# A change to a kernel

A Trainium2 kernel in Tile for eight cores. Each change is traced through the code before it is run; then its result is given, and at the end why.

## The inputs

From the reference program:

~~~python
kernel_name = 'mk_adj_resnorm_d2_adj_256_227f5c'
def setup_float32(seed: int = 0):
    np.random.seed(seed)
    _w = jnp.asarray
    def _rec_inputs():
        import jax
        import jax.numpy as jnp
        _gk = jax.random.key(0)
        x = -0.0003929 + 0.9999 * jax.random.normal(jax.random.fold_in(_gk, 1), (8, 2048, 256), jnp.float32)
        _w = (1.0 + jnp.arange(2048, dtype=jnp.float32)) ** -0.5
        _w = _w / _w.mean()
        _pij = jnp.clip(0.00195312 * _w[:, None] * _w[None, :], 0.0, 1.0)
        _a = jax.random.uniform(jax.random.fold_in(_gk, 2), (2048, 2048)) < _pij
        _a = jnp.logical_or(_a, jnp.swapaxes(_a, -1, -2))
        _a = jnp.logical_or(_a, jnp.eye(2048, dtype=bool))
        _af = _a.astype(jnp.float32)
        _af = _af * jax.random.uniform(jax.random.fold_in(_gk, 3), (2048, 2048), jnp.float32, 0.05, 1)
        adj = _af
        return x, adj
    x, adj = _rec_inputs()
    def _L0_gnn_setup():
        import jax, jax.numpy as jnp
        import numpy as np
        EPS = 1e-05
        def _batchnorm(x, gamma, beta):
            mu = jnp.mean(x, axis=0)
            var = jnp.var(x, axis=0)
            return (x - mu) * jax.lax.rsqrt(var + EPS) * gamma + beta
        key = jax.random.key(0)
        ks = jax.random.split(key, 4)
        b, n, d, h, o = (32, 2048, 256, 512, 256)
        features = jax.random.normal(ks[0], (b, n, d), dtype=jnp.float32)
        A = jax.random.uniform(ks[1], (n, n), dtype=jnp.float32)
        lim1 = float(np.sqrt(6.0 / (d + h)))
        W1 = jax.random.uniform(ks[2], (h, d), minval=-lim1, maxval=lim1, dtype=jnp.float32)
        b1 = jnp.zeros((h,), jnp.float32)
        lim2 = float(np.sqrt(6.0 / (h + o)))
        W2 = jax.random.uniform(ks[3], (o, h), minval=-lim2, maxval=lim2, dtype=jnp.float32)
        b2 = jnp.zeros((o,), jnp.float32)
        g1 = jnp.ones((h,), jnp.float32)
        be1 = jnp.zeros((h,), jnp.float32)
        g2 = jnp.ones((o,), jnp.float32)
        be2 = jnp.zeros((o,), jnp.float32)
        return {'features': features, 'A': A, 'W1': W1, 'b1': b1, 'g1': g1, 'be1': be1, 'W2': W2, 'b2': b2, 'g2': g2, 'be2': be2}
    _L0_gnn_all = _L0_gnn_setup()
    _L0_gnn_in = {k: v for k, v in _L0_gnn_all.items() if k in ('W1', 'b1', 'g1', 'be1', 'W2', 'b2', 'g2', 'be2', )}
    del _L0_gnn_all
    def _L1_gnn_setup():
        import jax, jax.numpy as jnp
        import numpy as np
        B, N, IN_DIM, OUT_DIM, H = (2, 4096, 256, 256, 4)
        HEAD_DIM = OUT_DIM // H
        EDGE_P = 0.01
        key = jax.random.key(0)
        k1, k2, k3 = jax.random.split(key, 3)
        h = jax.random.normal(k1, (B, N, IN_DIM), dtype=jnp.float32)
        W = jax.random.normal(k2, (IN_DIM, 3 * OUT_DIM), dtype=jnp.float32) / np.sqrt(IN_DIM)
        adj = (jax.random.uniform(k3, (N, N)) < EDGE_P).astype(jnp.float32)
        adj = jnp.maximum(adj, jnp.eye(N, dtype=jnp.float32))
        return {'h': h, 'W': W, 'adj': adj}
    _L1_gnn_all = _L1_gnn_setup()
    _L1_gnn_in = {k: v for k, v in _L1_gnn_all.items() if k in ('W', )}
    del _L1_gnn_all
    return {
        "x": x,
        "adj": adj,
        "L0_gnn_W1": _L0_gnn_in["W1"],
        "L0_gnn_b1": _L0_gnn_in["b1"],
        "L0_gnn_g1": _L0_gnn_in["g1"],
        "L0_gnn_be1": _L0_gnn_in["be1"],
        "L0_gnn_W2": _L0_gnn_in["W2"],
        "L0_gnn_b2": _L0_gnn_in["b2"],
        "L0_gnn_g2": _L0_gnn_in["g2"],
        "L0_gnn_be2": _L0_gnn_in["be2"],
        "L1_gnn_W": _L1_gnn_in["W"],
    }
def setup_inputs():
    return {k: jnp.asarray(v).astype(jnp.bfloat16) for k, v in setup_float32(0).items()}
~~~

## The kernel

This version passes the check below.

~~~python
import concourse.bass as bass
from concourse import mybir
FP = mybir.dt.float32
BF = mybir.dt.bfloat16
AF = mybir.ActivationFunctionType
ALU = mybir.AluOpType
AX = mybir.AxisListType
GROUPS = [list(range(8))]
EPS = 1e-5
N = 2048
D = 256
NT = 16
def input_shard_spec():
    return {}
def bc(ap, axis, shape):
    return ap.unsqueeze(axis).to_broadcast(shape)
def after(tc, inst, other, why):
    tc.add_manual_dep(inst.ins, other.ins.name,
                      mybir.DependencyInfo(mybir.DependencyClass.Sync, mybir.DependencyReason.DATA), reason=why)
def kernel(tc, ins, outs):
    nc = tc.nc
    V, S, G, T, SY = nc.vector, nc.scalar, nc.gpsimd, nc.tensor, nc.sync
    x, adj, out = ins["x"], ins["adj"], outs[0]
    W1, W2, W = ins["L0_gnn_W1"], ins["L0_gnn_W2"], ins["L1_gnn_W"]
    cpool = tc.alloc_tile_pool(name="const", bufs=1)
    early = tc.alloc_tile_pool(name="early", bufs=1)
    S.preload_act_table_set("natural_log_exp_and_others")
    pid = SY.partition_id()
    vpid = V.partition_id()
    sh = [early.tile([128, N], BF, name=f"sh{s}") for s in range(2)]
    adjv = adj.rearrange("(p r s) m -> p r s m", r=8, s=2)
    for s in range(2):
        SY.dma_start(out=sh[s][:], in_=adjv[:, bass.ds(pid, 1), s, :].rearrange("p r m -> p (r m)"))
    xb, xlds = [], []
    for b in range(8):
        t = early.tile([128, NT, D], BF, name=f"x{b}")
        xlds.append(SY.dma_start(out=t[:], in_=x[b].rearrange("(p t) d -> p t d", t=NT)))
        xb.append(t)
        if b == 1:
            xown = cpool.tile([128, 8, 2, D], BF, name="xown")
            xv = x.rearrange("b (p r s) d -> p b r (s d)", r=8, s=2)
            lown = SY.dma_start(out=xown[:].rearrange("p b s d -> p b (s d)"),
                                in_=xv[:, :, bass.ds(pid, 1), :].rearrange("p b r f -> p b (r f)"))
            xlds.append(lown)
    for i in range(2, len(xlds)):
        after(tc, xlds[i], xlds[i - 2], "few loads in flight")
    idf = cpool.tile([128, 128], FP, name="idf")
    G.memset(idf[:], 1.0)
    G.affine_select(out=idf[:], in_=idf[:], compare_op=ALU.is_equal, fill=0.0, base=0,
                    pattern=[[-1, 128]], channel_multiplier=1)
    ones = cpool.tile([128, 128], BF, name="ones")
    epsc = cpool.tile([128, 1], FP, name="epsc")
    onec = cpool.tile([128, 1], FP, name="onec")
    idb = cpool.tile([128, 128], BF, name="idb")
    sel = {k: cpool.tile([8 * k, k], FP, name=f"sel{k}") for k in (16, 8, 4)}
    def select(k):
        V.tensor_reduce(out=sel[k][:], in_=idf[0:8 * k, 0:8 * k].rearrange("p (r k) -> p k r", k=k), axis=AX.X, op=ALU.add)
    w1n = early.tile([128, 4, D], BF, name="w1n")
    G.dma_start(out=w1n[:], in_=W1.rearrange("(b p) d -> p b d", p=128))
    w2n = early.tile([128, 2, 512], BF, name="w2n")
    G.dma_start(out=w2n[:], in_=W2.rearrange("(b p) h -> p b h", p=128))
    wq = cpool.tile([128, 2, 768], BF, name="wq")
    G.dma_start(out=wq[:], in_=W.rearrange("(k p) c -> p k c", p=128))
    gb1 = cpool.tile([128, 2, 4], BF, name="gb1")
    G.dma_start(out=gb1[:, 0, :], in_=ins["L0_gnn_g1"].rearrange("(b p) -> p b", p=128))
    G.dma_start(out=gb1[:, 1, :], in_=ins["L0_gnn_be1"].rearrange("(b p) -> p b", p=128))
    gb2 = cpool.tile([128, 2, 2], BF, name="gb2")
    G.dma_start(out=gb2[:, 0, :], in_=ins["L0_gnn_g2"].rearrange("(b p) -> p b", p=128))
    G.dma_start(out=gb2[:, 1, :], in_=ins["L0_gnn_be2"].rearrange("(b p) -> p b", p=128))
    mask = cpool.tile([128, NT, 256], BF, name="mask")
    ATs = early.tile([128, NT, 256], BF, name="ATs")
    w1t = early.tile([128, 2, 512], BF, name="w1t")
    w2t = early.tile([128, 4, D], BF, name="w2t")
    st1 = cpool.tile([128, 4, 4, 6], FP, name="st1")
    st2 = cpool.tile([128, 2, 4, 6], FP, name="st2")
    ps1 = tc.alloc_tile_pool(name="ps1", bufs=1, space=bass.MemoryType.PSUM)
    def gather_sum(pl, k, name):
        pt = ps1.tile([k, 128], FP, name=f"{name}_pt", tag="misc", bufs=2)
        T.transpose(pt[:], pl, idf[:])
        mine = cpool.tile([k, 128], FP, name=f"{name}_mine")
        V.tensor_copy(out=mine[:], in_=pt[:])
        every = cpool.tile([8 * k, 128], FP, name=f"{name}_every")
        with tc.collective(replica_groups=GROUPS, shared_outs=[every[:]], sems=1) as cc:
            (recv,) = cc.sems
            inc = cc.remote_dma_broadcast_einops(every[:], mine[:], remote_sem=recv, repeat="R p f -> S (R p) f")
            trig = cc.last_trigger
            cc.wait_inc(recv, inc, acquire=[every[:]])
        tot = ps1.tile([128, k], FP, name=f"{name}_tot", tag="misc", bufs=2)
        T.matmul(tot[:], lhsT=every[:], rhs=sel[k][:], start=True, stop=True)
        return tot, trig
    shv = [sh[s][:].rearrange("q (p t) -> q t p", t=NT) for s in range(2)]
    rr = cpool.tile([128, 2, 2], FP, name="rr")
    dg = cpool.tile([128, 2, 128], FP, name="dg")
    dsum = cpool.tile([128, 2], FP, name="dsum")
    rs = cpool.tile([128, 2], FP, name="rs")
    pl0 = cpool.tile([128, 16], FP, name="pl0")
    cs = ps1.tile([128, 2, 16], FP, name="cs", tag="misc", bufs=2)
    def diag(s):
        V.tensor_tensor(out=dg[:, s, :],
                        in0=sh[s][:].rearrange("q (p r u) -> q u r p", r=8, u=2)[:, s, bass.ds(vpid, 1), :].rearrange("q r p -> q (r p)"),
                        in1=idf[:], op=ALU.mult)
    with tc.manual_schedule(engines={mybir.EngineType.DVE}):
        V.memset(ones[:], 1.0)
        V.memset(epsc[:], EPS)
        V.memset(onec[:], 1.0)
        V.memset(rr[:], 0.0)
        for s in range(2):
            for t in range(NT):
                T.matmul(cs[:, s, t:t + 1], lhsT=shv[s][:, t, :], rhs=ones[:, 0:1], start=True, stop=True)
        S.activation(ATs[:, 0:8, :].rearrange("p a b -> p (a b)"), sh[0][:], AF.Copy, accum_out=rr[:, 0, 0:1])
        S.activation(ATs[:, 0:4, :].rearrange("p a b -> p (a b)"), sh[1][:, 1024:2048], AF.Copy, accum_out=rr[:, 1, 0:1])
        V.tensor_copy(out=idb[:], in_=idf[:])
        select(16)
        diag(0)
        V.tensor_reduce(out=rr[:, 1, 1:2], in_=sh[1][:, 0:1024], axis=AX.X, op=ALU.add)
        diag(1)
        V.tensor_reduce(out=dsum[:], in_=dg[:], axis=AX.X, op=ALU.add)
        V.tensor_reduce(out=pl0[:], in_=cs[:].rearrange("p s t -> p t s"), axis=AX.X, op=ALU.add)
        V.tensor_reduce(out=rs[:], in_=rr[:], axis=AX.X, op=ALU.add)
        V.tensor_tensor(out=rs[:], in0=rs[:], in1=dsum[:], op=ALU.subtract)
        V.tensor_tensor(out=pl0[:, bass.ds(vpid * 2, 2)], in0=pl0[:, bass.ds(vpid * 2, 2)], in1=rs[:], op=ALU.add)
        deg, trig = gather_sum(pl0[:], 16, "deg")
    select(8)
    select(4)
    for ld in xlds[1:3]:
        after(tc, ld, trig, "the exchange goes ahead of the bulk loads")
    dinv = cpool.tile([128, 16], FP, name="dinv")
    S.activation(dinv[:], deg[:], AF.Ln, bias=onec[:])
    S.activation(dinv[:], dinv[:], AF.Exp, scale=-0.5)
    for q in range(4):
        p = ps1.tile([128, 4, 256], BF, name="trp", tag="w", bufs=3)
        for i in range(4):
            for s in range(2):
                T.transpose(p[:, i, s * 128:(s + 1) * 128], shv[s][:, 4 * q + i, :], idb[:])
        (V.tensor_copy if q % 2 == 0 else S.copy)(out=mask[:, 4 * q:4 * q + 4, :], in_=p[:])
    for b in range(4):
        p = ps1.tile([128, 2, 128], BF, name="wtp", tag="w", bufs=3)
        for k in range(2):
            T.transpose(p[:, k, :], w1n[:, b, k * 128:(k + 1) * 128], idb[:])
        S.copy(out=w1t[:, :, b * 128:(b + 1) * 128], in_=p[:])
    for b in range(2):
        p = ps1.tile([128, 4, 128], BF, name="wtp2", tag="w", bufs=3)
        for k in range(4):
            T.transpose(p[:, k, :], w2n[:, b, k * 128:(k + 1) * 128], idb[:])
        S.copy(out=w2t[:, :, b * 128:(b + 1) * 128], in_=p[:])
    for t in range(NT):
        V.tensor_scalar(out=ATs[:, t, :], in0=mask[:, t, :], scalar1=dinv[:, t:t + 1], scalar2=None, op0=ALU.mult)
    down = cpool.tile([128, 2], FP, name="down")
    V.tensor_copy(out=down[:], in_=dinv[:, bass.ds(vpid * 2, 2)])
    dgi = cpool.tile([128, 2, 128], BF, name="dgi")
    for s in range(2):
        V.tensor_scalar(out=dgi[:, s, :], in0=idb[:], scalar1=down[:, s:s + 1], scalar2=None, op0=ALU.mult)
    dbp = ps1.tile([128, 256], FP, name="dbp", tag="misc", bufs=2)
    T.matmul(dbp[:], lhsT=ones[:], rhs=dgi[:].rearrange("p a b -> p (a b)"), start=True, stop=True)
    dbc = cpool.tile([128, 256], FP, name="dbc")
    V.tensor_copy(out=dbc[:], in_=dbp[:])
    h, oT = [], []
    for c in range(4):
        agg = early.tile([128, 2, 2, 256], BF, name="agg", tag="agg", bufs=2)
        for bb in range(2):
            b = 2 * c + bb
            p = ps1.tile([128, 2, 256], FP, name="aggp", tag="z", bufs=3)
            for d in range(2):
                for t in range(NT):
                    T.matmul(p[:, d, :], lhsT=xb[b][:, t, d * 128:(d + 1) * 128], rhs=ATs[:, t, :], start=(t == 0), stop=False)
                for s in range(2):
                    T.matmul(p[:, d, s * 128:(s + 1) * 128], lhsT=xown[:, b, s, d * 128:(d + 1) * 128], rhs=dgi[:, s, :],
                             start=False, stop=(s == 1))
            V.tensor_tensor(out=agg[:, :, bb, :], in0=p[:], in1=bc(dbc[:], 1, [128, 2, 256]), op=ALU.mult)
        h.append(early.tile([128, 4, 512], BF, name=f"h{c}"))
        for hb in range(4):
            p = ps1.tile([128, 512], FP, name="hp", tag="w", bufs=3)
            for k in range(2):
                T.matmul(p[:], lhsT=w1t[:, k, hb * 128:(hb + 1) * 128], rhs=agg[:, k, :, :].rearrange("p a b -> p (a b)"),
                         start=(k == 0), stop=(k == 1))
            S.copy(out=h[c][:, hb, :], in_=p[:])
            V.bn_stats(out=st1[:, hb, c, :], in_=p[:])
    V.tensor_scalar(out=mask[:], in0=mask[:], scalar1=0.0, scalar2=None, op0=ALU.not_equal)
    def bn_coeffs(st, nb, gb, name):
        mv = cpool.tile([128, nb, 2], FP, name=f"{name}_mv")
        for b in range(nb):
            V.bn_aggr(out=mv[:, b, :], in_=st[:, b, :, :])
        pl = cpool.tile([128, 2, nb], FP, name=f"{name}_pl")
        V.tensor_copy(out=pl[:, 0, :], in_=mv[:, :, 0])
        V.tensor_tensor(out=pl[:, 1, :], in0=mv[:, :, 0], in1=mv[:, :, 0], op=ALU.mult)
        V.tensor_tensor(out=pl[:, 1, :], in0=pl[:, 1, :], in1=mv[:, :, 1], op=ALU.add)
        tot, _ = gather_sum(pl[:].rearrange("p a b -> p (a b)"), 2 * nb, name)
        m = cpool.tile([128, 2, nb], FP, name=f"{name}_m")
        V.tensor_scalar(out=m[:].rearrange("p a b -> p (a b)"), in0=tot[:], scalar1=0.125, scalar2=None, op0=ALU.mult)
        var = cpool.tile([128, nb], FP, name=f"{name}_var")
        V.tensor_tensor(out=var[:], in0=m[:, 0, :], in1=m[:, 0, :], op=ALU.mult)
        V.tensor_tensor(out=var[:], in0=m[:, 1, :], in1=var[:], op=ALU.subtract)
        sc = cpool.tile([128, nb], FP, name=f"{name}_sc")
        S.activation(sc[:], var[:], AF.Ln, bias=epsc[:])
        S.activation(sc[:], sc[:], AF.Exp, scale=-0.5)
        V.tensor_tensor(out=sc[:], in0=sc[:], in1=gb[:, 0, :], op=ALU.mult)
        sf = cpool.tile([128, nb], FP, name=f"{name}_sf")
        V.tensor_tensor(out=sf[:], in0=m[:, 0, :], in1=sc[:], op=ALU.mult)
        V.tensor_tensor(out=sf[:], in0=gb[:, 1, :], in1=sf[:], op=ALU.subtract)
        return sc, sf
    sc1, sf1 = bn_coeffs(st1, 4, gb1, "bn1")
    for c in range(4):
        for b in range(4):
            if b % 2 == 0:
                S.activation(h[c][:, b, :], h[c][:, b, :], AF.Relu, bias=sf1[:, b:b + 1], scale=sc1[:, b:b + 1])
            else:
                V.tensor_scalar(out=h[c][:, b, :], in0=h[c][:, b, :], scalar1=sc1[:, b:b + 1], scalar2=sf1[:, b:b + 1],
                                op0=ALU.mult, op1=ALU.add)
                V.tensor_scalar(out=h[c][:, b, :], in0=h[c][:, b, :], scalar1=0.0, scalar2=None, op0=ALU.max)
        oT.append(cpool.tile([128, 2, 512], BF, name=f"oT{c}"))
        for o in range(2):
            p = ps1.tile([128, 512], FP, name="op", tag="w", bufs=3)
            for k in range(4):
                T.matmul(p[:], lhsT=w2t[:, k, o * 128:(o + 1) * 128], rhs=h[c][:, k, :], start=(k == 0), stop=(k == 3))
            S.copy(out=oT[c][:, o, :], in_=p[:])
            V.bn_stats(out=st2[:, o, c, :], in_=p[:])
    LEAD = 3
    zs = {}
    def skip(g):
        zs[g] = ps1.tile([128, 2, 256], FP, name="z", tag="z", bufs=3)
        T.matmul(zs[g][:], lhsT=idb[:], rhs=xown[:, g, :, :], start=True, stop=False)
    for g in range(LEAD):
        skip(g)
    sc2, sf2 = bn_coeffs(st2, 2, gb2, "bn2")
    ds = cpool.tile([128, 2, 128], BF, name="ds")
    dt_ = cpool.tile([128, 2, 128], BF, name="dt")
    for o in range(2):
        V.tensor_scalar(out=ds[:, o, :], in0=idb[:], scalar1=sc2[:, o:o + 1], scalar2=None, op0=ALU.mult)
        V.tensor_scalar(out=dt_[:, o, :], in0=idb[:], scalar1=sf2[:, o:o + 1], scalar2=None, op0=ALU.mult)
    qt, kvs = [], []
    for g in range(8):
        q = cpool.tile([128, 4, 256], BF, name=f"q{g}")
        G.memset(q[:], 0.0)
        qt.append(q)
        kv = cpool.tile([128, 1032], BF, name=f"kvs{g}")
        G.memset(kv[:, 512:1032], 1.0)
        kvs.append(kv)
    early.release()
    x1 = xown
    late = tc.alloc_tile_pool(name="late", bufs=1, reuse_waits="tile")
    work = tc.alloc_tile_pool(name="work", bufs=2)
    def stats(z, n, nm):
        st = work.tile([128, n, 6], FP, name=f"{nm}st")
        mv = work.tile([128, n, 2], FP, name=f"{nm}mv")
        for i in range(n):
            V.bn_stats(out=st[:, i, :], in_=z[:, i, :])
            V.bn_aggr(out=mv[:, i, :], in_=st[:, i, :])
        return mv
    def rstd(mv, n, nm):
        r = work.tile([128, n], FP, name=f"{nm}r")
        S.activation(r[:], mv[:, :, 1], AF.Ln, bias=epsc[:])
        S.activation(r[:], r[:], AF.Exp, scale=-0.5)
        return r
    def normalise(E, z, mv, r, dst, n):
        for i in range(n):
            E.tensor_scalar(out=dst[:, i, :], in0=z[:, i, :], scalar1=mv[:, i, 0:1], scalar2=r[:, i:i + 1],
                            op0=ALU.subtract, op1=ALU.mult)
    KVR = 5
    def exchange(g, pieces):
        every = late.tile([128, 8, 1032], BF, name="kvr", tag="kvr", bufs=KVR)
        with tc.collective(replica_groups=GROUPS, shared_outs=[every[:]], sems=len(pieces)) as cc:
            incs = [cc.remote_dma_broadcast_einops(every[:, :, a:b], kvs[g][:, a:b], remote_sem=sem, repeat="R p f -> S p R f")
                    for sem, (a, b) in zip(cc.sems, pieces)]
            for sem, inc, (a, b) in zip(cc.sems, incs, pieces):
                cc.wait_inc(sem, inc, acquire=[every[:, :, a:b]])
        return every
    kvr = {}
    half = cpool.tile([128, 2], FP, name="half")
    V.memset(half[:], -0.5)
    def rows(g):
        z = zs[g]
        T.matmul(z[:], lhsT=ones[:], rhs=bc(dt_[:].rearrange("p a b -> p (a b)"), 1, [128, 2, 256]), start=False, stop=False)
        for i in range(2):
            col = (g % 2) * 256 + i * 128
            for o in range(2):
                T.matmul(z[:, i, o * 128:(o + 1) * 128], lhsT=oT[g // 2][:, o, col:col + 128], rhs=ds[:, o, :],
                         start=False, stop=(i == 1 and o == 1))
        mv = stats(z, 2, "ln1")
        normalise(V, z, mv, rstd(mv, 2, "ln1"), x1[:, g, :, :], 2)
    xts = {}
    def turn(g):
        tp = ps1.tile([128, 2, 256], BF, name="tp", tag="w", bufs=3)
        for i in range(2):
            for k in range(2):
                T.transpose(tp[:, k, i * 128:(i + 1) * 128], x1[:, g, i, k * 128:(k + 1) * 128], idb[:])
        xts[g] = work.tile([128, 2, 256], BF, name="xt")
        V.tensor_copy(out=xts[g][:], in_=tp[:])
    def keys(g):
        xt = xts[g]
        kk = ps1.tile([128, 2, 256], FP, name="kk", tag="w", bufs=3)
        for a in range(2):
            for k in range(2):
                T.matmul(kk[:, a, :], lhsT=wq[:, k, 256 + a * 128:256 + (a + 1) * 128], rhs=xt[:, k, :],
                         start=(k == 0), stop=(k == 1))
        S.copy(out=kvs[g][:, 0:512], in_=kk[:].rearrange("p a n -> p (a n)"))
        vp = ps1.tile([128, 2, 256], FP, name="vp", tag="w", bufs=3)
        for i in range(2):
            for k in range(2):
                T.matmul(vp[:, i, :], lhsT=xt[:, k, i * 128:(i + 1) * 128], rhs=wq[:, k, 512:768], start=(k == 0), stop=(k == 1))
        (V.tensor_copy if g % 2 == 0 else S.copy)(
            out=kvs[g][:, 512:1032].rearrange("p (i h d) -> p i h d", i=2, h=4)[:, :, :, 0:64],
            in_=vp[:].rearrange("p i (h d) -> p i h d", h=4))
        if g < KVR:
            kvr[g] = exchange(g, [(0, 512), (512, 1032)] if g == 0 else [(0, 1032)])
    def queries(g):
        xt = xts.pop(g)
        qp = ps1.tile([128, 2, 256], FP, name="qp", tag="w", bufs=3)
        for a in range(2):
            for k in range(2):
                T.matmul(qp[:, a, :], lhsT=wq[:, k, a * 128:(a + 1) * 128], rhs=xt[:, k, :], start=(k == 0), stop=(k == 1))
        qv = qt[g][:].rearrange("p (a b) n -> p a b n", b=2)
        for b in range(2):
            S.copy(out=qv[64 * b:64 * b + 64, :, b, :], in_=qp[64 * b:64 * b + 64, :, :])
    with tc.manual_schedule(engines={mybir.EngineType.PE, mybir.EngineType.Pool}):
        for g in range(LEAD):
            rows(g)
        turn(0)
        for g in range(8):
            if g < 7:
                turn(g + 1)
            keys(g)
            if g + LEAD < 8:
                skip(g + LEAD)
                rows(g + LEAD)
            queries(g)
    ps1.release()
    pss = tc.alloc_tile_pool(name="pss", bufs=3, space=bass.MemoryType.PSUM, reuse_waits="tile")
    psa = tc.alloc_tile_pool(name="psa", bufs=1, space=bass.MemoryType.PSUM, reuse_waits="tile")
    accs, pms = {}, {}
    rc = cpool.tile([128, 8, 2, 4], FP, name="rc")
    WHOLE, HALVES = [0, 1], ([0], [1])
    def scores(g, ii, n, shift=None):
        js, c0, w = ([n], 0, 256) if len(ii) == 2 else ([2 * n, 2 * n + 1], ii[0] * 128, 128)
        s = pss.tile([128, 4, len(js), w], FP, name="s", tag="s")
        for hh in range(4):
            for x_, j in enumerate(js):
                k0 = (hh // 2) * 256 + (j % 2) * 128
                T.matmul(s[:, hh, x_, :], lhsT=kvr[g][:, j // 2, k0:k0 + 128], rhs=qt[g][:, hh, c0:c0 + w], start=True,
                         stop=(shift is None))
                if shift is not None:
                    T.matmul(s[:, hh, x_, :], lhsT=idb[0:4, hh:hh + 1].to_broadcast([4, 128]), rhs=shift[:, c0:c0 + w],
                             start=False, stop=True)
        e = work.tile([128, 4, len(js), w], BF, name="e", tag="e", bufs=3)
        S.activation(e[:], s[:], AF.Exp, scale=0.125)
        pm = work.tile([128, 4, len(js), w], BF, name="pm", tag="pm", bufs=6)
        V.tensor_tensor(out=pm[:], in0=e[:], in1=bc(mask[:, js[0]:js[-1] + 1, c0:c0 + w], 1, [128, 4, len(js), w]), op=ALU.mult)
        pms[g, ii[0], n] = js, pm
    def values(g, ii, n):
        js, pm = pms.pop((g, ii[0], n))
        if n == 0:
            accs[g, ii[0]] = [psa.tile([128, 4, 65], FP, name="acc", tag=f"acc{i}") for i in ii]
        for x_, j in enumerate(js):
            for i in ii:
                c0 = 0 if len(ii) == 1 else i * 128
                for hh in range(4):
                    v0 = 512 + (j % 2) * 260 + hh * 65
                    T.matmul(accs[g, ii[0]][i - ii[0]][:, hh, :], lhsT=pm[:, hh, x_, c0:c0 + 128],
                             rhs=kvr[g][:, j // 2, v0:v0 + 65], start=(j == 0 and hh == 0), stop=(j == NT - 1),
                             skip_group_check=True)
    outv = out.rearrange("b (p r s) d -> b p r (s d)", r=8, s=2)
    def finish(g, ii, quick, flags):
        n, i0 = len(ii), ii[0]
        z = work.tile([128, n, 256], FP, name="z2", tag="z2", bufs=3)
        for i, a in enumerate(accs.pop((g, i0))):
            V.reciprocal(out=rc[:, g, i0 + i, :], in_=a[:, :, 64])
            V.tensor_tensor(out=z[:, i, :].rearrange("p (h d) -> p h d", h=4), in0=a[:, :, 0:64],
                            in1=bc(rc[:, g, i0 + i, :], 2, [128, 4, 64]), op=ALU.mult)
        V.tensor_tensor(out=z[:], in0=z[:], in1=x1[:, g, i0:i0 + n, :], op=ALU.add)
        w = n * 256 + 2 * flags
        y = work.tile([128, w], BF, name="y", tag="y")
        mv = stats(z, n, "ln2")
        yv = y[:, 0:n * 256].rearrange("p (s d) -> p s d", s=n)
        if quick:
            normalise(V, z, mv, rstd(mv, n, "ln2"), yv, n)
        else:
            r = work.tile([128, n], FP, name="ln2p")
            G.tensor_scalar(out=r[:], in0=mv[:, :, 1], scalar1=EPS, scalar2=None, op0=ALU.add)
            G.tensor_tensor(out=r[:], in0=r[:], in1=half[:, 0:n], op=ALU.pow)
            normalise(G, z, mv, r, yv, n)
        if flags:
            safe(y[:, n * 256:w])
        every = late.tile([128, 8, w], BF, name="yr", tag="yr", bufs=2)
        with tc.collective(replica_groups=GROUPS, shared_outs=[every[:]], sems=1) as cc:
            (recv,) = cc.sems
            inc = cc.remote_dma_broadcast_einops(every[:], y[:], remote_sem=recv, repeat="R p f -> S p R f")
            cc.wait_inc(recv, inc, acquire=[every[:]])
        SY.dma_start(out=outv[g][:, :, i0 * 256:(i0 + n) * 256], in_=every[:, :, 0:n * 256])
        return every
    def safe(dst):
        lo = work.tile([128, 64], FP, name="lo")
        flat = rc[:].rearrange("p g i h -> p (g i h)")
        V.tensor_scalar(out=lo[:], in0=flat, scalar1=1e-30, scalar2=None, op0=ALU.is_ge)
        hi = work.tile([128, 64], FP, name="hi")
        V.tensor_scalar(out=hi[:], in0=flat, scalar1=1e20, scalar2=None, op0=ALU.is_le)
        V.tensor_tensor(out=lo[:], in0=lo[:], in1=hi[:], op=ALU.mult)
        V.tensor_reduce(out=dst[:, 0:1], in_=lo[:], axis=AX.X, op=ALU.min)
        V.tensor_copy(out=dst[:, 1:2], in_=dst[:, 0:1])
    steps = [(g, WHOLE, n) for g in range(7) for n in range(NT)] + [(7, ii, n) for ii in HALVES for n in range(8)]
    waiting = []
    def drain(lag):
        last = None
        while len(waiting) > lag:
            g, ii, n = waiting.pop(0)
            values(g, ii, n)
            if n == (15 if len(ii) == 2 else 7):
                last = finish(g, ii, g == 7, g == 7 and ii == [1])
                if g + KVR < 8:
                    kvr[g + KVR] = exchange(g + KVR, [(0, 1032)])
        return last
    def lag(ii, n):
        if len(ii) == 1:
            return (3, 3, 3, 4, 5, 4, 3, 2)[n]
        return 3 if n < 3 or n > 11 else 4 if n == 3 or n > 8 else 5
    with tc.manual_schedule(engines={mybir.EngineType.PE, mybir.EngineType.Pool}):
        for g, ii, n in steps:
            scores(g, ii, n)
            waiting.append((g, ii, n))
            drain(lag(ii, n))
        last = drain(0)
    flag = work.tile([128, 1], BF, name="flag")
    V.tensor_reduce(out=flag[:], in_=last[:, :, 256], axis=AX.X, op=ALU.min)
    cnt = psa.tile([1, 1], FP, name="cnt", tag="acc0")
    T.matmul(cnt[:], lhsT=flag[:], rhs=ones[:, 0:1], start=True, stop=True)
    unsafe = work.tile([1, 1], mybir.dt.int32, name="unsafe")
    V.tensor_scalar(out=unsafe[:], in0=cnt[:], scalar1=127.5, scalar2=None, op0=ALU.is_lt)
    redo = nc.values_load(unsafe[0:1, 0:1], min_val=0, max_val=1)
    with tc.If(redo > 0):
        fb = tc.alloc_tile_pool(name="fb", bufs=1)
        for g in range(8):
            kvr[g] = exchange(g, [(0, 1032)])
            shift = fb.tile([4, 2, 128], BF, name="shift", tag="shift", bufs=1)
            for i in range(2):
                pen = fb.tile([128, 8, 256], BF, name="pen", tag="pen", bufs=1)
                for j in range(NT):
                    p = pss.tile([128, 128], BF, name="pent", tag="s")
                    T.transpose(p[:], mask[:, j, i * 128:(i + 1) * 128], idb[:])
                    V.tensor_scalar(out=pen[:, j // 2, (j % 2) * 128:(j % 2) * 128 + 128], in0=p[:], scalar1=1.0, scalar2=3e38,
                                    op0=ALU.subtract, op1=ALU.mult)
                m = fb.tile([128, 4, 8], FP, name="m", tag="m", bufs=2)
                for r in range(8):
                    s = pss.tile([128, 4, 256], FP, name="sm", tag="s")
                    for hh in range(4):
                        k0 = (hh // 2) * 256
                        T.matmul(s[:, hh, :], lhsT=qt[g][:, hh, i * 128:(i + 1) * 128], rhs=kvr[g][:, r, k0:k0 + 256],
                                 start=True, stop=True)
                    for a in range(2):
                        sm = fb.tile([128, 2, 256], FP, name="smm", tag="smm", bufs=1)
                        V.tensor_tensor(out=sm[:], in0=s[:, 2 * a:2 * a + 2, :], in1=bc(pen[:, r, :], 1, [128, 2, 256]), op=ALU.add)
                        V.tensor_reduce(out=m[:, 2 * a:2 * a + 2, r], in_=sm[:], axis=AX.X, op=ALU.max)
                mx = fb.tile([128, 4], FP, name="mx", tag="mx", bufs=2)
                V.tensor_reduce(out=mx[:], in_=m[:], axis=AX.X, op=ALU.max)
                p = pss.tile([4, 128], FP, name="mt", tag="s")
                T.transpose(p[:], mx[:], idf[:])
                V.tensor_scalar(out=shift[:, i, :], in0=p[:], scalar1=-1.0, scalar2=None, op0=ALU.mult)
            for j in range(NT):
                scores(g, WHOLE, j, shift[:].rearrange("h i n -> h (i n)"))
                values(g, WHOLE, j)
            finish(g, WHOLE, True, False)
        fb.release()
    for p in (psa, pss, work, late, cpool):
        p.release()
~~~

## The check

Each version is built for the chip and then run in the instruction-level simulator with its race detector on. The run must end, and the outputs must be finite and agree with the reference within bounds. A version can fail by a data race, a semaphore race, a deadlock, NaN or inf, wrong values, a read of memory that it has not written, or a refusal by the build. The simulator fills memory that was never written with NaN and refuses most reads of bytes that still belong to an earlier tile. Tile gives a tile its slot at its first write; tiles of one tag take their slots in the order in which the code first writes them, while other ready work may be reordered; a deadlock over slots is found when the kernel is built.

## Change 1, to the kernel above

~~~diff
--- before.py
+++ after.py
@@ -214,13 +214,13 @@
                 T.matmul(p[:], lhsT=w2t[:, k, o * 128:(o + 1) * 128], rhs=h[c][:, k, :], start=(k == 0), stop=(k == 3))
             S.copy(out=oT[c][:, o, :], in_=p[:])
             V.bn_stats(out=st2[:, o, c, :], in_=p[:])
-    LEAD = 3
+    FIRST, LEAD = 4, 3
     zs = {}
-    def skip(g):
-        zs[g] = ps1.tile([128, 2, 256], FP, name="z", tag="z", bufs=3)
+    def skip(g, pool, tag):
+        zs[g] = pool.tile([128, 2, 256], FP, name="z", tag=tag, bufs=2 if tag == "p" else 3)
         T.matmul(zs[g][:], lhsT=idb[:], rhs=xown[:, g, :, :], start=True, stop=False)
     for g in range(LEAD):
-        skip(g)
+        skip(g, ps1, "z")
     sc2, sf2 = bn_coeffs(st2, 2, gb2, "bn2")
     ds = cpool.tile([128, 2, 128], BF, name="ds")
     dt_ = cpool.tile([128, 2, 128], BF, name="dt")
@@ -267,9 +267,13 @@
     kvr = {}
     half = cpool.tile([128, 2], FP, name="half")
     V.memset(half[:], -0.5)
+    def run(pieces):
+        for _ in pieces:
+            pass
     def rows(g):
         z = zs[g]
         T.matmul(z[:], lhsT=ones[:], rhs=bc(dt_[:].rearrange("p a b -> p (a b)"), 1, [128, 2, 256]), start=False, stop=False)
+        yield
         for i in range(2):
             col = (g % 2) * 256 + i * 128
             for o in range(2):
@@ -277,54 +281,60 @@
                          start=False, stop=(i == 1 and o == 1))
         mv = stats(z, 2, "ln1")
         normalise(V, z, mv, rstd(mv, 2, "ln1"), x1[:, g, :, :], 2)
+        yield
     xts = {}
-    def turn(g):
-        tp = ps1.tile([128, 2, 256], BF, name="tp", tag="w", bufs=3)
+    def turn(g, pool, tag):
+        tp = pool.tile([128, 2, 256], BF, name="tp", tag=tag, bufs=2 if tag == "p" else 3)
         for i in range(2):
             for k in range(2):
                 T.transpose(tp[:, k, i * 128:(i + 1) * 128], x1[:, g, i, k * 128:(k + 1) * 128], idb[:])
         xts[g] = work.tile([128, 2, 256], BF, name="xt")
         V.tensor_copy(out=xts[g][:], in_=tp[:])
-    def keys(g):
+        yield
+    def keys(g, pool, tag):
         xt = xts[g]
-        kk = ps1.tile([128, 2, 256], FP, name="kk", tag="w", bufs=3)
+        kk = pool.tile([128, 2, 256], FP, name="kk", tag=tag, bufs=2 if tag == "p" else 3)
         for a in range(2):
             for k in range(2):
                 T.matmul(kk[:, a, :], lhsT=wq[:, k, 256 + a * 128:256 + (a + 1) * 128], rhs=xt[:, k, :],
                          start=(k == 0), stop=(k == 1))
+            yield
         S.copy(out=kvs[g][:, 0:512], in_=kk[:].rearrange("p a n -> p (a n)"))
-        vp = ps1.tile([128, 2, 256], FP, name="vp", tag="w", bufs=3)
+        vp = pool.tile([128, 2, 256], FP, name="vp", tag=tag, bufs=2 if tag == "p" else 3)
         for i in range(2):
             for k in range(2):
                 T.matmul(vp[:, i, :], lhsT=xt[:, k, i * 128:(i + 1) * 128], rhs=wq[:, k, 512:768], start=(k == 0), stop=(k == 1))
-        (V.tensor_copy if g % 2 == 0 else S.copy)(
+            yield
+        (V.tensor_copy if g % 2 == 0 or g >= FIRST else S.copy)(
             out=kvs[g][:, 512:1032].rearrange("p (i h d) -> p i h d", i=2, h=4)[:, :, :, 0:64],
             in_=vp[:].rearrange("p i (h d) -> p i h d", h=4))
         if g < KVR:
             kvr[g] = exchange(g, [(0, 512), (512, 1032)] if g == 0 else [(0, 1032)])
-    def queries(g):
+    def queries(g, pool, tag):
         xt = xts.pop(g)
-        qp = ps1.tile([128, 2, 256], FP, name="qp", tag="w", bufs=3)
+        qp = pool.tile([128, 2, 256], FP, name="qp", tag=tag, bufs=2 if tag == "p" else 3)
         for a in range(2):
             for k in range(2):
                 T.matmul(qp[:, a, :], lhsT=wq[:, k, a * 128:(a + 1) * 128], rhs=xt[:, k, :], start=(k == 0), stop=(k == 1))
+            yield
         qv = qt[g][:].rearrange("p (a b) n -> p a b n", b=2)
         for b in range(2):
             S.copy(out=qv[64 * b:64 * b + 64, :, b, :], in_=qp[64 * b:64 * b + 64, :, :])
     with tc.manual_schedule(engines={mybir.EngineType.PE, mybir.EngineType.Pool}):
         for g in range(LEAD):
-            rows(g)
-        turn(0)
-        for g in range(8):
-            if g < 7:
-                turn(g + 1)
-            keys(g)
-            if g + LEAD < 8:
-                skip(g + LEAD)
-                rows(g + LEAD)
-            queries(g)
+            run(rows(g))
+        run(turn(0, ps1, "w"))
+        for g in range(FIRST):
+            if g < FIRST - 1:
+                run(turn(g + 1, ps1, "w"))
+            run(keys(g, ps1, "w"))
+            if g + LEAD < FIRST:
+                skip(g + LEAD, ps1, "z")
+                run(rows(g + LEAD))
+            run(queries(g, ps1, "w"))
     ps1.release()
-    pss = tc.alloc_tile_pool(name="pss", bufs=3, space=bass.MemoryType.PSUM, reuse_waits="tile")
+    pss = tc.alloc_tile_pool(name="pss", bufs=2, space=bass.MemoryType.PSUM, reuse_waits="tile")
+    psp = tc.alloc_tile_pool(name="psp", bufs=2, space=bass.MemoryType.PSUM, reuse_waits="tile")
     psa = tc.alloc_tile_pool(name="psa", bufs=1, space=bass.MemoryType.PSUM, reuse_waits="tile")
     accs, pms = {}, {}
     rc = cpool.tile([128, 8, 2, 4], FP, name="rc")
@@ -407,14 +417,27 @@
                 if g + KVR < 8:
                     kvr[g + KVR] = exchange(g + KVR, [(0, 1032)])
         return last
+    def later(g):
+        skip(g, psp, "p")
+        yield
+        yield from rows(g)
+        for _ in range(3):
+            yield
+        yield from turn(g, psp, "p")
+        yield
+        yield from keys(g, psp, "p")
+        yield from queries(g, psp, "p")
     def lag(ii, n):
         if len(ii) == 1:
             return (3, 3, 3, 4, 5, 4, 3, 2)[n]
         return 3 if n < 3 or n > 11 else 4 if n == 3 or n > 8 else 5
     with tc.manual_schedule(engines={mybir.EngineType.PE, mybir.EngineType.Pool}):
         for g, ii, n in steps:
+            if n == 0 and ii[0] == 0:
+                todo = later(g + FIRST) if g + FIRST < 8 else iter(())
             scores(g, ii, n)
             waiting.append((g, ii, n))
+            next(todo, None)
             drain(lag(ii, n))
         last = drain(0)
     flag = work.tile([128, 1], BF, name="flag")
@@ -457,5 +480,5 @@
                 values(g, WHOLE, j)
             finish(g, WHOLE, True, False)
         fb.release()
-    for p in (psa, pss, work, late, cpool):
+    for p in (psa, psp, pss, work, late, cpool):
         p.release()
~~~

### Trace

**Step 1, the diff by hunk.**
- `FIRST, LEAD = 4, 3`. `skip(g, pool, tag)` takes its PSUM pool and tag, with `bufs` 2 for tag "p" and 3 otherwise.
- `run`, plus `rows`, `turn`, `keys` and `queries` as generators. The tiles z, tp, kk, vp and qp go to `pool`/`tag`. The v copy moves to V for `g >= FIRST`.
- The first manual block covers only groups 0 to 3, in ps1.
- `pss` goes from bufs 3 to 2. New `psp` has bufs 2.
- `later(g)` chains skip, rows, turn, keys and queries. The step loop creates it for `g + FIRST` at n = 0 and advances it with `next(todo, None)` between `scores` and `drain`.
- `psp` joins the release list.

**Step 2, do the PSUM banks fit?** ps1 holds misc 2, w 3 and z 3, which is 8 banks, and it is released before the new pools open. An `s` tile is 4 x 256 fp32 = 4096 bytes, two banks, in both forms ([128,4,1,256] and [128,4,2,128]); two of them take 4 banks. Tag "p" tiles are at most 2 x 256 fp32 = 2048 bytes, so two take 2 banks. acc0 and acc1 are 4 x 65 x 4 = 1040 bytes each, padded to a bank, so 2 more. The total is 8 of 8. Each z owns its bank, so its `start=True` clears no other group's bits (the Trainium skill, "PSUM — Partial Sum Buffer", gives the cleared zone as one bank by the written quadrants). This fits.

**Step 3, does the first block cover groups 0 to 3?** `run(rows(0..2))` uses the z tiles of the three early skips. At g = 0, `g + LEAD` = 3 < 4, so `skip(3)` and `rows(3)` run. At g = 1, 4 < 4 is false. `turn(0)` precedes the loop, and turns 1, 2, 3 come at g = 0, 1, 2, so `x1[3]` is written before `turn(3)`. `keys(0..3)` exchange kvs 0 to 3, all below KVR = 5. `run` exhausts each generator, including the code after the last yield. Complete.

**Step 4, how does `later(g)` spread over `next` calls?**
- Call 1: skip.
- Call 2: the bias matmul of `rows`.
- Call 3: the oT matmuls, stats and normalise.
- Calls 4, 5, 6: the three bare yields. The yield closing `rows` ends call 3, so call 4 stops at the first of them.
- Call 7: `turn`.
- Call 8: the bare yield.
- Calls 9, 10: the two halves of kk.
- Call 11: `S.copy(out=kvs[g][:, 0:512], ...)`, then vp half 0.
- Call 12: vp half 1.
- Call 13: the v copy, `if g < KVR` exchange, then qp half 0.
- Call 14: qp half 1.
- Call 15: the two copies into qt, and the end.

One call is made per step, so call k falls at n = k - 1, and 16 steps finish a group. `later(4)` runs in g = 0, `later(5)` in g = 1, `later(6)` in g = 2, `later(7)` in g = 3.

**Step 5, can the two "p" slots lock up?** The first-write order is z4, tp4, kk4, vp4, qp4, z5. tp4 takes the second slot. kk4 can take z4's slot once it is released, which follows normalise, and that precedes tp4's own data. vp4 can take tp4's slot after tp4's copy, qp4 can take kk4's after kk4's copy, z5 can take vp4's after vp4's copy. Each awaited reader is written earlier in the code and rests on earlier matmuls only. No cycle shows. xt has two slots and one live user per group here.

**Step 6, are the other moved operands ready?** `skip(4)` reads `xown[:, 4]`, which is in cpool and still raw, since normalise of group 4 comes after. `oT`, `ds`, `dt_`, `ones` and `idb` are in cpool, which stays alive. The V copy of v reads one PSUM input, vp, and writes SBUF; that is legal. `qt[4]` is filled at g = 0, n = 14 and read at g = 4; `qt[7]` at g = 3, n = 14, read at g = 7. In time.

**Step 7, who writes kvs[5] before it is broadcast?** For g >= 5 `keys` does not exchange. The exchange remains in `drain`:
`last = finish(g, ii, g == 7, ...)` then `if g + KVR < 8: kvr[g + KVR] = exchange(g + KVR, [(0, 1032)])`.
So group 5 is sent when group 0 finishes. In the earlier code all eight `keys` ran before any step; here group 5's keys run inside g = 1.

When does group 0 finish? After step (0, n = 15), lag 3 leaves (0,13), (0,14), (0,15) waiting. At (1,0) lag is 3, the list is 4 long, and (0,13) is popped. At (1,1), (0,14). At (1,2), (0,15): `n == 15` is true, so `finish(0)` runs and `exchange(5)` is emitted.

By then `later(5)` has had calls at n = 0, 1, 2: skip, bias and rows only. Its kk copy is call 11, at n = 10. The broadcast thus comes eight steps before `S.copy(out=kvs[5][:, 0:512], ...)` in program order.

**Step 8, what does that broadcast read?** It reads `kvs[5][:, 0:1032]`. The only earlier writer is `G.memset(kv[:, 512:1032], 1.0)`. Columns 512 to 1031 hold ones; columns 0 to 511 have no writer. Can Tile move the later copy ahead? Its dependencies come from access order: a read traced first makes the later S.copy a write after read, which must wait for the broadcast. So no schedule puts the keys first. kvs is a cpool tile with bufs 1 and its own tag, whose slot is taken at the memset, so nothing earlier fills those bytes under another name in the printed lines.

Is any refusal earlier? A slot exists through the memset, so there is no missing-allocation ground at build. The printed lines do not show any build check of partly written tiles.

**Step 9, the remaining exchanges.** `exchange(4)` sits in call 13 of `later(4)`, after both copies, at g = 0, n = 12; it is sound. `exchange(6)` comes with `finish(1)` at (2,2) and `exchange(7)` with `finish(2)` at (3,2); keys 6 and 7 come at n = 10 to 12 of those groups. Both have the same fault. Were the bytes only carried along, NaN keys would reach `scores(5)` and the exponential.

**Step 10, weighing.** Banks, slots and generator coverage close. The certain fault, on every schedule, is the broadcast of `kvs[5][:, 0:512]` before any write, at step (1,2). It is met before any arithmetic uses the data, so a read of unwritten memory is forecast first. NaN on the way is the near alternative, since the simulator's fill is NaN. Reordering by Tile cannot save it.

Verdict before the run: it reads memory that it has not written, or goes out of bounds (chance of passing: 3 in 100).

### Result

The version read memory that it had not written, or went out of bounds.

~~~text
concourse.bass_interp.WorkerFailure: Worker process crashed during simulation: 1 (exit code 1), 2 (exit code 1), 3 (exit code 1), 6 (exit code 1), 7 (exit code 1), 8 (exit code 1)
Worker 1 raised RuntimeError: Attempt to read data for sbuf tensor kvs5_898 (id: 88) accessed memory that's partially uninitialized
(The other workers' errors are in this exception's `raised`, and on stderr.)
~~~

## Trying a fix

Step 8 found it: `kvs5_898` is `kvs[5]`, broadcast over columns 0 to 1031 at step (1,2) while only 512 to 1031 are written. Exchanges 6 and 7 share the slip. The send must follow both copies in `keys`, so all exchanges belong there.

~~~diff
--- before.py
+++ after.py
@@ -309,6 +309,5 @@
             out=kvs[g][:, 512:1032].rearrange("p (i h d) -> p i h d", i=2, h=4)[:, :, :, 0:64],
             in_=vp[:].rearrange("p i (h d) -> p i h d", h=4))
-        if g < KVR:
-            kvr[g] = exchange(g, [(0, 512), (512, 1032)] if g == 0 else [(0, 1032)])
+        kvr[g] = exchange(g, [(0, 512), (512, 1032)] if g == 0 else [(0, 1032)])
     def queries(g, pool, tag):
         xt = xts.pop(g)
@@ -415,6 +414,4 @@
             if n == (15 if len(ii) == 2 else 7):
                 last = finish(g, ii, g == 7, g == 7 and ii == [1])
-                if g + KVR < 8:
-                    kvr[g + KVR] = exchange(g + KVR, [(0, 1032)])
         return last
     def later(g):
~~~

Exchanges 5, 6 and 7 now follow both copies, at steps (1,12), (2,12) and (3,12). Each reuses the `kvr` slot of group 0, 1 or 2, whose last `values` are traced at (1,2), (2,2) and (3,2), so the five slots suffice. All arrive in code order before `scores(5)`. Space totals stay as they were. What remains is a hidden fault in the spread PSUM work or a semaphore race. Chance of passing: 86 in 100.

The patched version passed the check.

The run confirms that the exchanges inside `keys` cure the fault and that no other fault stops the check; the patched version was not run on a chip. The two hunks were not tested apart. The interleaving and the bank split stay. Given up is the send of groups 5 to 7 right after `finish`. `drain` could be mended instead, by sending group 5 after `finish(1)`, and so on; that form was not run.

## Why change 1 failed

The deciding rule, no read before a write, comes from the stated check. Before the change, all eight `keys(g)` ran ahead of the first step, and this protected the late `exchange(g + KVR, [(0, 1032)])` in `drain`.

The result on a chip could be wrong too (not run): as the code orders it, stale bytes would go out as keys and ones as values, and `scores(5)` and `values(5)` would use them.

The trace in hindsight. The forecast was right. Step 7 decided it, by placing `exchange(5)` eight steps ahead of the keys copy; Step 8 matched the half-written tile to the memset. Step 8 rests on Tile ordering the later copy after the traced read; the message fits that. The same fault for groups 6 and 7 (Step 9) is not named in the printed message; the patched version sends both from `keys`, so it is gone there. The pass also bears out that the slots of Step 5 do not lock up, and the bank total of Step 2.

To carry over. When producers are deferred into an interleaved loop, place every remaining consumer of their buffers, here the broadcast in `drain`, on the same step count and check that it comes after the producer's write.
